# A change to a kernel

A Trainium2 kernel in raw Bass. Each change is traced through the code before it is run; then its result is given, and at the end why.

## The inputs

From the reference program:

~~~python
kernel_name = 'mk_adaln_d1_jaxref_r4_f8030c'
_drawn_inputs = setup_inputs
def setup_inputs(seed: int=0):
    np.random.seed(seed)
    _w = jnp.asarray
    def _L0_attn_setup():
        import jax, jax.numpy as jnp
        import numpy as np
        BATCH, SEQ, D_MODEL, D_STATE = (4, 1024, 512, 256)
        key = jax.random.key(seed)
        kx, kb, kc = jax.random.split(key, 3)
        x = jax.random.normal(kx, (BATCH, SEQ, D_MODEL), dtype=jnp.float32)
        B = jax.random.normal(kb, (D_STATE, D_MODEL), dtype=jnp.float32) * 0.01
        C = jax.random.normal(kc, (D_MODEL, D_STATE), dtype=jnp.float32) * 0.01
        D = jnp.zeros((D_MODEL,), dtype=jnp.float32)
        return {'x': x, 'B': B, 'C': C, 'D': D}
    _L0_attn_in = _L0_attn_setup()
    def _L0_ffn_setup():
        import jax, jax.numpy as jnp
        import numpy as np
        E = 8
        K = 2
        DIM = 512
        INTER = 352
        N_SHARED = 2
        STD = 0.02
        key = jax.random.key(seed)
        ks = jax.random.split(key, 9)
        B, S = (2, 512)
        return {'x': jax.random.normal(ks[0], (B, S, DIM), dtype=jnp.float32), 'gate_w': jax.random.normal(ks[1], (E, DIM), dtype=jnp.float32) * STD, 'router_bias': jnp.zeros((E,), dtype=jnp.float32), 'W1': jax.random.normal(ks[2], (E, DIM, INTER), dtype=jnp.float32) * STD, 'W3': jax.random.normal(ks[3], (E, DIM, INTER), dtype=jnp.float32) * STD, 'W2': jax.random.normal(ks[4], (E, INTER, DIM), dtype=jnp.float32) * STD, 'sw1': jax.random.normal(ks[5], (N_SHARED * INTER, DIM), dtype=jnp.float32) * STD, 'sw3': jax.random.normal(ks[6], (N_SHARED * INTER, DIM), dtype=jnp.float32) * STD, 'sw2': jax.random.normal(ks[7], (DIM, N_SHARED * INTER), dtype=jnp.float32) * STD}
    _L0_ffn_in = _L0_ffn_setup()
    _L0_c = _w((lambda *s: np.random.randn(*s).astype(np.float32) * 0.05)(1, 512))
    _L0_wmod = _w((lambda *s: np.random.randn(*s).astype(np.float32) * 0.05)(512, 6 * 512) * 512 ** (-0.5))
    _d = {'L0_attn_x': _L0_attn_in['x'], 'L0_attn_B': _L0_attn_in['B'], 'L0_attn_C': _L0_attn_in['C'], 'L0_attn_D': _L0_attn_in['D'], 'L0_ffn_gate_w': _L0_ffn_in['gate_w'], 'L0_ffn_router_bias': _L0_ffn_in['router_bias'], 'L0_ffn_W1': _L0_ffn_in['W1'], 'L0_ffn_W3': _L0_ffn_in['W3'], 'L0_ffn_W2': _L0_ffn_in['W2'], 'L0_ffn_sw1': _L0_ffn_in['sw1'], 'L0_ffn_sw3': _L0_ffn_in['sw3'], 'L0_ffn_sw2': _L0_ffn_in['sw2'], 'L0_c': _L0_c, 'L0_wmod': _L0_wmod}
    _x0 = _d['L0_attn_x']
    _d['L0_attn_x'] = jax.random.normal(jax.random.fold_in(jax.random.key(seed), 1), (1, 2048, 512), dtype=_x0.dtype)
    del _x0
    return _d
def setup_inputs(seed=0):
    import zlib
    import numpy as np
    out = dict(_drawn_inputs(seed))
    spreads = {'L0_attn_D': (0.0, 0.325), 'L0_ffn_router_bias': (0.0, 0.8)}
    factors = {'L0_attn_B': 6.532,
     'L0_attn_C': 6.521,
     'L0_ffn_gate_w': 8.0,
     'L0_ffn_W1': 7.96,
     'L0_ffn_W3': 7.806,
     'L0_ffn_W2': 7.794,
     'L0_ffn_sw1': 3.999,
     'L0_ffn_sw3': 3.911,
     'L0_ffn_sw2': 3.904}
    for name, (base, spread) in spreads.items():
        noise = np.random.default_rng([zlib.crc32(name.encode()), seed]).standard_normal(out[name].shape)
        drawn = base * np.exp(spread * noise) if base else spread * noise
        out[name] = jnp.asarray(drawn.astype(out[name].dtype))
    for name, factor in factors.items():
        out[name] = (out[name] * factor).astype(out[name].dtype)
    return out
~~~

## The kernel

This version passes the check below. Parts that the changes do not touch are left out, as marked.

~~~python
from contextlib import ExitStack
import concourse.bass as bass
from concourse import mybir
F32 = mybir.dt.float32
F32R = mybir.dt.float32r
BF16 = mybir.dt.bfloat16
I32 = mybir.dt.int32
U32 = mybir.dt.uint32
ALU = mybir.AluOpType
ACT = mybir.ActivationFunctionType
AX = mybir.AxisListType
P = 128
T, D, N, F, E = 2048, 512, 256, 352, 8
KD, KN = D // P, N // P
NT = T // P
NP = NT // 2
KF = -(-F // P)
FP = KF * P
UP = 2 * F
WSZ = KD * UP + KF * D
WDN = KD * UP
PIECES = [(0, WDN // 2), (WDN // 2, WDN), (WDN, WSZ)]
# ... lines 23 to 30 left out
BIG = 3.0e38
# ... lines 32 to 48 left out
def build(nc, x, ccol, wmod, bt, ct, dvec, gwt, rb, w_all, consts, out):
# ... lines 50 to 52 left out
    with ExitStack() as ctx:
        def sb(name, shape, dt=F32):
            return ctx.enter_context(nc.sbuf_tensor(name, shape, dt))
        def sem(name):
            return ctx.enter_context(nc.semaphore(name))
        bank = [ctx.enter_context(nc.psum_tensor(f"bank{i}", [P, 512], F32)) for i in range(8)]
# ... lines 59 to 61 left out
        ident = const("ident")
        tri_b = sb("tri_b", [P, P], BF16)
        ones_b = sb("ones_b", [P, P], BF16)
        x_all = sb("x_all", [P, NT, D])
        whi = sb("whi", [P, 2 * WSZ], F32R)
        wlo = sb("wlo", [P, 2 * WSZ], F32R)
        raw = sb("raw", [P, WSZ])
        mods = sb("mods", [P, 6, D])
        a12 = sb("a12", [P, 2, D])
        bhi = sb("bhi", [P, KD, N], F32R)
        blo = sb("blo", [P, KD, N], F32R)
        chi = sb("chi", [P, KN, D], F32R)
        clo = sb("clo", [P, KN, D], F32R)
        gw = sb("gw", [P, KD, E])
        rbias = sb("rbias", [P, E])
        cols = sb("cols", [P, 2, KD])
        bsa = sb("bsa", [P, KN])
# ... lines 79 to 83 left out
        tbuf = sb("tbuf", [P, 2, D])
        tmpa = sb("tmpa", [P, 2, D])
        h2 = sb("h2", [P, 2, D])
        thi = sb("thi", [P, KD, 2 * P], F32R)
        tlo = sb("tlo", [P, KD, 2 * P], F32R)
        st = sb("st", [P, KN, 2 * P])
        shi = sb("shi", [P, KN, 2 * P], F32R)
        slo = sb("slo", [P, KN, 2 * P], F32R)
        xtf = sb("xtf", [P, 2, D])
        bn1 = sb("bn1", [P, 2, 6])
        bn2 = sb("bn2", [P, 2, 6])
        mv1 = sb("mv1", [P, 2, 2])
# ... lines 96 to 98 left out
        rs1 = sb("rs1", [P, 2])
# ... lines 100 to 129 left out
        xbl = tlo[:, :, :].rearrange("p a b -> p (a b)").rearrange("p (b d) -> p b d", b=2)
# ... lines 131 to 134 left out
        xin = h2
        ybuf = tmpa
# ... lines 137 to 151 stand in the diff
        s_silb = sem("s_silb")
        s_mod = sem("s_mod")
        s_modc = sem("s_modc")
        s_colT = sem("s_colT")
        s_cols = sem("s_cols")
# ... lines 157 to 163 stand in the diff
        chain = sem("chain")
        pchain = sem("pchain")
        s_bn1, s_st1, s_rs1, s_ve1 = sem("s_bn1"), sem("s_st1"), sem("s_rs1"), sem("s_ve1")
        s_bn2, s_st2, s_rs2, s_ve2 = sem("s_bn2"), sem("s_st2"), sem("s_rs2"), sem("s_ve2")
        s_t = sem("s_t")
        s_tT = sem("s_tT")
        s_thi = sem("s_thi")
        s_tlo = sem("s_tlo")
        s_stp = sem("s_stp")
        s_tanh = sem("s_tanh")
        s_shi = sem("s_shi")
        s_slo = sem("s_slo")
        s_xa, s_xb, s_xd = sem("s_xa"), sem("s_xb"), sem("s_xd")
        s_at = sem("s_at")
        s_x1 = sem("s_x1")
# ... lines 179 to 194 left out
        for sec in "ASC":
            for n in ("xt", "xhi", "xlo", "up", "silu", "g", "gt", "ghi", "glo", "dn", "y", "idx"):
                q[sec, n] = sem(f"{n}_{sec}")
            q[sec, "xin"] = [sem(f"xin{j}_{sec}") for j in range(2)]
            q[sec, "ydma"] = [sem(f"ydma{j}_{sec}") for j in range(2)]
        s_gath = [sem(f"s_gath{j}") for j in range(2)]
# ... lines 201 to 206 stand in the diff
            with eng.Fori(5, NP) as it:
                body(it, 5, NP - 1)
            for it in range(NP, NP + 4):
                body(it, it, it)
# ... lines 211 to 222 left out
        def live(lag, lo, hi):
            return lo - lag >= 0 and hi - lag < NP
# ... lines 225 to 244 left out
        @block.sync
        def _(sp):
# ... lines 247 to 272 stand in the diff
            sp.dma_start(ys[SMIN * P:, :].rearrange("(s p) d -> p s d", p=P),
                         zrow[:, :].unsqueeze(1).to_broadcast([P, SMAX - SMIN, D])).then_inc(s_pad, 16)
            sp.dma_start(xs[E * R:, :], zrow[:, :]).then_inc(s_pad, 16)
            sp.wait_ge(s_mod, 6)
            for g in range(2, 4):
                tiles(g)
            def body(it, lo, hi):
                if live(3, lo, hi):
                    p = it - 3
                    left = value(sp, p * 64)
                    sp.wait_ge(s_nat, p * 16 + 16)
                    if is_last(lo):
                        sp.wait_ge(s_xd, NP)
                    elif lo > 3:
                        sp.wait_ge(s_scat, left)
                    sp.dma_start(hrow[is_last(lo)], hs[bass.ds(p * 2 * P, 2 * P), :].rearrange("(b p) d -> p b d", p=P)
                                 ).then_inc(s_hrow[is_last(lo)], 16)
                if live(2, lo, hi):
                    p = it - 2
                    sp.wait_ge(s_h2, p * 2 + 2)
                    sp.dma_start(hs[bass.ds(p * 2 * P, 2 * P), :].rearrange("(b p) d -> p b d", p=P),
                                 h2[:, :, :]).then_inc(s_nat, 16)
# ... lines 295 to 355 left out
        def _(pool):
# ... lines 357 to 376 left out
            def with_d(it, lo, hi):
                if live(1, lo, hi):
                    p = it - 1
                    pool.wait_ge(s_t, p * 2 + 2)
                    if lo > 1:
                        pool.wait_ge(s_xd, p)
                    for j in range(2):
                        pool.tensor_tensor(tmpa[:, j, :], tbuf[:, j, :], a12[:, 0, :], ALU.mult).then_inc(s_xa, 1)
                    pool.wait_ge(s_xa, p * 2 + 2)
                    for j in range(2):
                        pool.tensor_tensor(tmpa[:, j, :], tmpa[:, j, :], a12[:, 1, :], ALU.add).then_inc(s_xb, 1)
                    pool.wait_ge(s_xb, p * 2 + 2)
# ... lines 389 to 395 stand in the diff
                    pool.wait_ge(s_st2, p * 2 + 2)
                    pool.tensor_tensor(ve2[:, :], mv2[:, :, 1], eps_t[:, :], ALU.add).then_inc(s_ve2, 1)
                    pool.wait_ge(s_ve2, p + 1)
                    if lo > 2:
                        pool.wait_ge(s_h2, p * 2)
                    pool.tensor_tensor(rs2[:, :], ve2[:, :], mhalf[:, :], ALU.pow).then_inc(s_rs2, 1)
                if live(0, lo, hi):
                    pool.wait_ge(s_st1, it * 2 + 2)
                    pool.tensor_tensor(ve1[:, :], mv1[:, :, 1], eps_t[:, :], ALU.add).then_inc(s_ve1, 1)
                    pool.wait_ge(s_ve1, it + 1)
# ... lines 406 to 412 stand in the diff
                    fetch(0, WSZ, lambda: None)
                def scatter():
                    p = it - 3
                    landed, known = value(pool, p * 16 + 16), value(pool, p * KR + KR)
                    pool.wait_ge(s_fold, 1)
                    pool.wait_ge(s_hrow[is_last(lo)], 16 if is_last(lo) else landed)
                    pool.wait_ge(s_rt, known)
                    for j in range(2):
                        for k in range(2):
                            pool.indirect_dma_start(
                                xs[:, :], bass.IndirectOffsetOnAxis(ap=idx4[is_last(lo)][:, 2 * j + k:2 * j + k + 1],
                                                              axis=0),
                                hrow[is_last(lo)][:, j, :], None).then_inc(s_scat, 16)
                if live(3, lo, hi) and is_last(lo):
                    scatter()
                if live(3, lo, hi) and not is_last(lo):
                    scatter()
# ... lines 430 to 446 stand in the diff
            down_a = raw[:, WDN:WSZ].rearrange("p (m d) -> p m d", d=D)
            pool.tensor_tensor(down_a, down_a, mods[:, 5, :].unsqueeze(1).to_broadcast([P, KF, D]),
                               ALU.mult).then_inc(s_w2g, 1)
            iterations(pool, body, 3)
            def table(at, low_, high_):
                return pool.value_load(ti[0:1, bass.ds(at, 1)], min_val=low_, max_val=high_)
# ... lines 453 to 457 left out
            fetch(table(TB_ORDER + 1, 0, E), 0, lambda: pool.wait_ge(q["A", "dn"], NT))
# ... lines 459 to 487 left out
        def _(act):
            def hidden(p, j, lo):
                n = p * 2 + (j + 1)
                act.wait_ge(q["A", "up"], n)
                if lo > 3 or j:
                    act.wait_ge(q["A", "g"], p * 2 + j)
                act.activation(s1[:, :], bank[2][:, 0:F], ACT.Silu).then_inc(q["A", "silu"], 1)
                act.wait_ge(q["A", "gt"], n)
                if lo > 3 or j:
                    act.wait_ge(q["A", "dn"], p * 2 + j)
                act.activation(gth[:, :], bank[4 + j][:, 0:FP], ACT.Copy).then_inc(q["A", "ghi"], 1)
            def first_weights(k):
                a, b = PIECES[k]
                act.wait_ge(l_w0[k], 16)
# ... lines 502 to 520 stand in the diff
                    if lo > 3:
                        act.wait_ge(q["A", "up"], p * 2)
                        act.wait_ge(s_gate, p)
                    else:
                        act.wait_ge(s_gb, 1)
                    for j in range(2):
                        act.activation(xah[:, j, :], bank[4 + j][:, :], ACT.Copy).then_inc(q["A", "xhi"], 1)
                        act.activation(xtf[:, j, :], bank[4 + j][:, :], ACT.Copy).then_inc(s_xtf, 1)
                    act.wait_ge(s_gate, p + 1)
                    act.activation(sc[:, bass.ds(p * 2, 2), :],
                                   bank[7][:, 0:2 * E].rearrange("p (b e) -> p b e", b=2),
                                   ACT.Sigmoid).then_inc(s_sc, 1)
                    if lo == 3:
# ... lines 534 to 553 stand in the diff
                    hidden(it - 3, 1, lo)
            act.wait_ge(l_small, 32)
            act.activation(sil[:, :], c_in[:, :], ACT.Silu).then_inc(s_sil, 1)
# ... lines 557 to 571 stand in the diff
                act.activation(xbh[:, j, :], bank[j][:, :], ACT.Copy).then_inc(q["S", "xhi"], 1)
            def result(i, j, first):
# ... lines 574 to 576 left out
                act.activation(ybuf[:, j, :], bank[5 + j][:, :], ACT.Copy).then_inc(q["S", "y"], 1)
# ... lines 578 to 593 left out
            act.wait_ge(s_stp, NP)
# ... lines 595 to 599 left out
        def _(pe):
            def product(dst, pairs):
                n = len(pairs)
                for m, (ah, al, bh, bl) in enumerate(pairs):
                    pe.matmul(dst, ah, bh, start=(m == 0), stop=False)
                    pe.matmul(dst, ah, bl, start=False, stop=False)
# ... lines 606 to 634 stand in the diff
                return mm
            def up(sec, i, j, off, there=None):
                xh, xl = (xah, xal) if sec == "A" else (xbh, xbl)
                pe.wait_ge(q[sec, "xlo"], i * 2 + (j + 1))
                for m in range(KD):
                    a = slice(m * P, (m + 1) * P)
                    if there and m % (KD // 2) == 0:
                        pe.wait_ge(w_ready, there[m // (KD // 2)])
                    for h in range(2):
# ... lines 644 to 648 left out
                        mm = pe.matmul(dst, xl[:, j, a], wh, start=False, stop=(m == KD - 1))
                mm.then_inc(q[sec, "up"], 1)
            def down(sec, i, j, off, to, there=None):
# ... lines 652 to 654 left out
                for m in range(KF):
                    a = slice(m * P, (m + 1) * P)
                    w = off + (WDN + m * D)
                    wh, wl = whi[:, bass.ds(w, D)], wlo[:, bass.ds(w, D)]
# ... lines 659 to 661 left out
                    mm = pe.matmul(dst, gtl[:, a], wh, start=False, stop=(m == KF - 1))
                mm.then_inc(q[sec, "dn"], 1)
            def turn_g(dst):
# ... lines 665 to 703 stand in the diff
                    down("A", it - 4, 1, 0, 0)
                if is_last(lo):
                    last_tile()
                if live(3, lo, hi):
# ... lines 708 to 712 left out
                    for j in range(2):
                        for k in range(KD):
                            mm = pe.matmul(bank[7][:, j * E:(j + 1) * E], xtf[:, j, k * P:(k + 1) * P],
# ... lines 716 to 739 left out
                if live(3, lo, hi):
                    pe.wait_ge(s_xtf, (it - 3) * 2 + 2)
# ... lines 742 to 757 stand in the diff
                        ranks()
                if live(3, lo, hi):
                    p = it - 3
                    if lo > 3:
                        pe.wait_ge(q["A", "y"], (it - 4) * 2 + 1)
                    if lo == hi == 3:
                        pe.wait_ge(w_ready, NW)
# ... lines 765 to 779 stand in the diff
                transposes(bank[j], xin[:, j, :]).then_inc(q["S", "xt"], 1)
            off_b = [pe.alloc_register(f"off_b{j}") for j in range(2)]
            need_up = [pe.alloc_register(f"need_up{k}") for k in range(2)]
            need_dn = [pe.alloc_register(f"need_dn{j}") for j in range(2)]
            def look_up(n, j):
                pe.reg_mov(off_b[j], pe.value_load(ti[0:1, bass.ds(n + TB_OFF, 1)], min_val=0, max_val=WSZ))
                need = pe.value_load(ti[0:1, bass.ds(n + TB_NEED, 1)], min_val=NW, max_val=NW * (E + 1))
# ... lines 787 to 826 left out
        def _(dve):
            count = [0]
            def link(ins, wait=True):
                count[0] += 1
                ins.then_inc(chain, 1)
                if wait:
                    dve.wait_ge(chain, count[0])
            dve.wait_ge(l_small, 32)
            link(dve.tensor_copy(tri_b[:, :], const("tri")))
            link(dve.tensor_copy(ones_b[:, :], const("ones")))
# ... lines 837 to 848 stand in the diff
                dve.wait_ge(q["A", "silu"], n)
                if lo > 3 or j:
                    dve.wait_ge(q["A", "gt"], p * 2 + j)
                dve.tensor_tensor(gbuf[:, 0:F], s1[:, :], bank[3][:, 0:F], ALU.mult).then_inc(q["A", "g"], 1)
            def low_a(p, j, lo):
                dve.wait_ge(q["A", "ghi"], p * 2 + (j + 1))
                dve.tensor_tensor(gtl[:, :], bank[4 + j][:, 0:FP], gth[:, :].bitcast(F32),
                                  ALU.subtract).then_inc(q["A", "glo"], 1)
            def finish_a(p, j, lo):
                dve.wait_ge(q["A", "dn"], p * 2 + (j + 1))
                xt = x_all[:, bass.ds(p * 2 + j, 1), :].rearrange("p a d -> p (a d)")
                dve.tensor_tensor(xt, bank[j][:, :], xt, ALU.add).then_inc(q["A", "y"], 1)
            def route(it, lo, hi, *which):
# ... lines 862 to 867 left out
                for n in which:
                    if n == 0:
                        dve.wait_ge(s_sc, p + 1)
                        ins = dve.tensor_tensor(sel[:, :, :], sc[:, pair, :],
# ... lines 872 to 874 left out
                    if n in (1, 7):
                        ins = dve.tensor_reduce(rm[:, :], sel[:, :, :], AX.X, ALU.max)
                    if n in (2, 8):
                        ins = dve.tensor_tensor(ra[:, :, :], sel[:, :, :], of_both(rm), ALU.is_equal)
                    if n in (3, 9):
                        ins = dve.scalar_tensor_tensor(rc[:, :, :], ra[:, :, :], -float(E), io8, ALU.mult, ALU.add)
                    if n in (4, 10):
                        ins = dve.tensor_reduce(ri[:, :], rc[:, :, :], AX.X, ALU.min)
                    if n in (5, 11):
                        ins = dve.tensor_tensor(oh[n // 11][:, pair, :], io, of_both(ri), ALU.is_equal)
                    if n == 6:
                        ins = dve.scalar_tensor_tensor(sel[:, :, :], oh[0][:, pair, :], -BIG, sel[:, :, :],
                                                       ALU.mult, ALU.add)
                    if n == 12:
                        ins = dve.tensor_tensor(mask[:, :, :], oh[0][:, pair, :], oh[1][:, pair, :], ALU.add)
                    if n == 13:
                        dve.wait_ge(s_rank, p + 1)
                        ins = dve.tensor_tensor(rc[:, :, :], bank[7][:, 2 * E:4 * E].rearrange("p (t e) -> p t e", e=E),
                                                rbase[:, :].unsqueeze(1).to_broadcast([P, 2, E]), ALU.add)
                    if n == 14:
                        ins = dve.tensor_tensor(rbase[:, :], bank[7][:, 4 * E:5 * E], rbase[:, :], ALU.add)
# ... lines 896 to 906 left out
            S, J = SMAX, E + 2
# ... lines 908 to 919 left out
            done, used = (state[r0, S * E + n * J * E:S * E + (n + 1) * J * E].rearrange("o (s e) -> o s e", e=E)
# ... lines 921 to 943 left out
            def table_rest():
# ... lines 945 to 958 left out
                link(dve.tensor_reduce(tr[:, 1:1 + J], done, AX.X, ALU.add), False)
                link(dve.tensor_reduce(tr[:, 1 + J:1 + 2 * J], used, AX.X, ALU.add))
# ... lines 961 to 963 left out
            def first_weights(k):
                a, b = PIECES[k]
# ... lines 966 to 984 stand in the diff
                        dve.wait_ge(s_xtf, p * 2 + (j + 1))
                        dve.tensor_tensor(xal[:, j, :], bank[4 + j][:, :], xah[:, j, :].bitcast(F32),
                                          ALU.subtract).then_inc(q["A", "xlo"], 1)
                if live(2, lo, hi):
                    p = it - 2
                    dve.wait_ge(s_at, p + 1)
                    dve.wait_ge(s_xd, p + 1)
                    for j in range(2):
                        xt = x_all[:, bass.ds(p * 2 + j, 1), :].rearrange("p a d -> p (a d)")
# ... lines 994 to 1000 stand in the diff
                if live(2, lo, hi):
                    p = it - 2
                    done = value(dve, p * 2 + 2)
                    dve.wait_ge(l_small, 32)
                    dve.wait_ge(s_x1, done)
                    for j in range(2):
                        xt = x_all[:, bass.ds(p * 2 + j, 1), :].rearrange("p a d -> p (a d)")
                        dve.bn_stats(bn2[:, j, :], xt).then_inc(s_bn2, 1)
                if live(0, lo, hi):
                    done = value(dve, it * 2 + 2)
                    dve.wait_ge(l_small, 32)
# ... lines 1012 to 1017 stand in the diff
                    dve.wait_ge(s_bn2, done)
# ... lines 1019 to 1022 left out
                between(0)
                if live(3, lo, hi):
                    product_a(it - 3, 0, lo)
                between(1)
                if live(2, lo, hi):
                    p = it - 2
                    dve.wait_ge(s_st2, p * 2 + 2)
# ... lines 1030 to 1035 stand in the diff
                                                 ALU.subtract, ALU.mult).then_inc(s_u, 1)
                        between(2 + j)
                else:
                    between(2, 3)
                if live(4, lo, hi):
                    finish_a(it - 4, 1, lo)
# ... lines 1042 to 1047 stand in the diff
                        dve.scalar_tensor_tensor(h2[:, j, :], h2[:, j, :], rs2[:, j:j + 1], mods[:, 3, :],
                                                 ALU.mult, ALU.add).then_inc(s_h2, 1)
                        between(5 + j)
                else:
                    between(5, 6)
                if live(3, lo, hi) and not is_last(lo):
# ... lines 1054 to 1078 stand in the diff
                    table_rows()
                if lo == 3:
                    first_weights(2)
                if live(3, lo, hi):
                    product_a(it - 3, 1, lo)
                between(13, 14, 15)
                if live(3, lo, hi):
                    finish_a(it - 3, 0, lo)
                between(16)
                if live(3, lo, hi):
                    low_a(it - 3, 1, lo)
                between(17, 18, 19)
                if is_last(lo):
                    table_rest()
# ... lines 1093 to 1125 stand in the diff
            for g in range(2, 4):
                dve.wait_ge(l_x[g], 16)
            body(4, 4, 4)
            with dve.Fori(5, NP) as it:
                body(it, 5, NP - 1)
# ... lines 1131 to 1159 left out
            def finish(i, c, j):
                dve.wait_ge(q["S", "dn"], i * 2 + (j + 1))
                xt = x_all[:, bass.ds(c * 2 + j, 1), :].rearrange("p a d -> p (a d)")
# ... lines 1163 to 1187 left out
                dve.tensor_tensor(gbuf[:, 0:F], s1[:, :], bank[3][:, 0:F], ALU.mult).then_inc(q["S", "g"], 1)
# ... lines 1189 to 1262 left out
~~~

## The check

Each version is built for the chip and then run in the instruction-level simulator with its race detector on. The run must end, and the outputs must be finite and agree with the reference within bounds. A version can fail by a data race, a semaphore race, a deadlock, NaN or inf, wrong values, a read of memory that it has not written, or a refusal by the build. The simulator fills memory that was never written with NaN and refuses most reads of bytes that still belong to an earlier tile.

## Change 1, to the kernel above

~~~diff
--- before.py
+++ after.py
@@ -137,15 +137,16 @@
         hrow = [mods[:, 0:2, :], tmpa[:, :, :]]
         btr = xtf[:, :, :].rearrange("p b d -> p (b d)").rearrange("p (k n) -> p k n", k=KD)
         cga = h2
-        dbc = st[:, :, :].rearrange("p k n -> p (k n)")
+        dbc = a12[:, 1, :]
         silb = [gbuf[:, k * P:(k + 1) * P] for k in range(KF)] + [big3[:, 0:P]]
-        ring = [x_all[:, NT // 2 + r * KD:NT // 2 + (r + 1) * KD, :] for r in range(2)] + [
-            raw[:, r * KD * D:(r + 1) * KD * D].rearrange("p (k n) -> p k n", k=KD) for r in range(2)]
+        ring = [x_all[:, r:r + KD, :] for r in (NT // 2, NT // 2 + KD, KD)]
         l_small = sem("l_small")
         l_gate = sem("l_gate")
+        l_bt = sem("l_bt")
         l_attn = sem("l_attn")
         l_x = [sem(f"l_x{g}") for g in range(4)]
-        l_wm = [sem(f"l_wm{j}") for j in range(4)]
+        l_x23 = sem("l_x23")
+        l_wm = [sem(f"l_wm{j}") for j in range(3)]
         l_w0 = [sem(f"l_w0{k}") for k in range(NW)]
         s_w0 = sem("s_w0")
         s_sil = sem("s_sil")
@@ -157,7 +158,10 @@
         s_bsaT = sem("s_bsaT")
         s_ga, s_gb = sem("s_ga"), sem("s_gb")
         s_cga = sem("s_cga")
-        s_bhi = sem("s_bhi")
+        s_bhi, s_blo = sem("s_bhi"), sem("s_blo")
+        s_chi = sem("s_chi")
+        s_sign, s_abs = sem("s_sign"), sem("s_abs")
+        s_xu = sem("s_xu")
         s_fold = sem("s_fold")
         s_foldc = sem("s_foldc")
         s_a12 = sem("s_a12")
@@ -201,6 +205,7 @@
         s_c2, s_c3, s_c4 = sem("s_c2"), sem("s_c3"), sem("s_c4")
         block = ctx.enter_context(nc.Block())
         WM = [1, 0, 2, 4, 3, 5]
+        SLOT, LOADED, MBANK = [0, 1, 2, 0, 1, 0], [16, 16, 16, 32, 32, 48], [0, 1, 0, 1, 7, 4]
         def iterations(eng, body, first=0):
             for it in range(first, 5):
                 body(it, it, it)
@@ -247,26 +252,32 @@
             wm_v = wmod.rearrange("(k p) (j n) -> j p k n", p=P, j=6)
             x_v = x.rearrange("(g b p) d -> g p b d", b=4, p=P)
             def piece(i):
-                if i >= 4:
-                    sp.wait_ge(s_mod, i - 3)
-                sp.dma_start(ring[i % 4], wm_v[WM[i]]).then_inc(l_wm[i % 4], 16)
+                if i >= 3:
+                    sp.wait_ge(s_mod, [1, 2, 4][i - 3])
+                sp.dma_start(ring[SLOT[i]], wm_v[WM[i]]).then_inc(l_wm[SLOT[i]], 16)
             def tiles(g):
                 sp.dma_start(x_all[:, 4 * g:4 * g + 4, :], x_v[g]).then_inc(l_x[g], 16)
             sp.dma_start(c_in[:, :], ccol).then_inc(l_small, 16)
             sp.dma_start(cst[:, :], consts).then_inc(l_small, 16)
             piece(0)
+            sp.dma_start(x_all[:, 0:2, :], x_v[0][:, 0:2, :]).then_inc(l_x[0], 16)
             piece(1)
-            tiles(0)
+            sp.dma_start(x_all[:, 2:4, :], x_v[0][:, 2:4, :]).then_inc(l_x23, 16)
+            sp.dma_start(btr, bt).then_inc(l_bt, 16)
             piece(2)
-            sp.dma_start(btr, bt).then_inc(l_attn, 16)
+            sp.dma_start(cga[:, :, :], ct).then_inc(l_attn, 16)
             sp.dma_start(dbc, dvec.to_broadcast([P, D])).then_inc(l_attn, 16)
-            sp.dma_start(cga[:, :, :], ct).then_inc(l_attn, 16)
-            for i in range(3, 6):
-                piece(i)
-            sp.wait_ge(s_mod, 4)
-            for k, (a, b) in enumerate(PIECES):
+            piece(3)
+            def shared(k):
+                a, b = PIECES[k]
                 sp.dma_start(raw[:, a:b], w_all[SHARED_A * P:(SHARED_A + 1) * P, a:b]).then_inc(l_w0[k], 16)
+            shared(0)
+            shared(1)
+            piece(4)
+            sp.wait_ge(s_mod, 3)
             tiles(1)
+            piece(5)
+            shared(2)
             sp.dma_start(gw[:, :, :], gwt).then_inc(l_gate, 16)
             sp.dma_start(rbias[:, :], rb.to_broadcast([P, E])).then_inc(l_gate, 16)
             sp.wait_ge(pchain, 3)
@@ -389,7 +400,7 @@
                     xp = x_all[:, bass.ds(p * 2, 2), :]
                     pool.tensor_tensor(xp, xp, tmpa[:, :, :], ALU.add).then_inc(s_xd, 1)
             def body(it, lo, hi):
-                if lo > 1:
+                if lo > 2:
                     with_d(it, lo, hi)
                 if live(2, lo, hi):
                     p = it - 2
@@ -406,7 +417,7 @@
                     if lo > 0:
                         pool.wait_ge(s_t, it * 2)
                     pool.tensor_tensor(rs1[:, :], ve1[:, :], mhalf[:, :], ALU.pow).then_inc(s_rs1, 1)
-                if lo == 1:
+                if lo == 2:
                     with_d(it, lo, hi)
                 if lo == hi == 3:
                     pool.wait_ge(w_ready, NW)
@@ -430,17 +441,30 @@
                 if lo in (NP, NP + 1):
                     low(1, WSZ, [[0, 1], [2]][lo - NP])
             body(0, 0, 0)
+            pool.wait_ge(s_t, 2)
+            pool.wait_ge(s_modc, 1)
+            for j in range(2):
+                pool.tensor_tensor(tmpa[:, j, :], tbuf[:, j, :], mods[:, 1, :], ALU.mult).then_inc(s_xa, 1)
+            body(1, 1, 1)
+            pool.wait_ge(s_xa, 2)
+            pool.wait_ge(s_modc, 2)
+            for j in range(2):
+                pool.tensor_tensor(tmpa[:, j, :], tmpa[:, j, :], mods[:, 0, :], ALU.add).then_inc(s_xb, 1)
             pool.wait_ge(s_ga, 1)
-            pool.wait_ge(l_attn, 48)
+            pool.wait_ge(l_attn, 32)
             for n in range(KN):
                 pool.tensor_tensor(cga[:, n, :], cga[:, n, :], mods[:, 2, :], ALU.mult).then_inc(s_cga, 1)
             pool.tensor_tensor(a12[:, 0, :], dbc, mods[:, 2, :], ALU.mult).then_inc(s_a12, 1)
             pool.wait_ge(s_a12, 1)
+            pool.wait_ge(s_xb, 2)
+            for j in range(2):
+                pool.tensor_tensor(tmpa[:, j, :], tmpa[:, j, :], a12[:, 0, :], ALU.mult).then_inc(s_xu, 1)
+            pool.wait_ge(s_xu, 2)
+            pool.tensor_tensor(x_all[:, 0:2, :], x_all[:, 0:2, :], tmpa[:, :, :], ALU.add).then_inc(s_xd, 1)
             pool.tensor_tensor(a12[:, 1, :], a12[:, 0, :], mods[:, 0, :], ALU.mult).then_inc(s_a12, 1)
             pool.wait_ge(s_a12, 2)
             pool.tensor_tensor(a12[:, 0, :], a12[:, 0, :], mods[:, 1, :], ALU.mult).then_inc(s_a12, 1)
             pool.wait_ge(s_a12, 3)
-            body(1, 1, 1)
             body(2, 2, 2)
             pool.wait_ge(s_gb, 1)
             pool.wait_ge(l_w0[NW - 1], 16)
@@ -502,19 +526,30 @@
                 if k == NW - 1:
                     act.wait_ge(s_w2g, 1)
                 act.activation(whi[:, a:b], raw[:, a:b], ACT.Copy).then_inc(s_w0, 1)
+            def turned(p, lo):
+                act.wait_ge(s_tT, p + 1)
+                if lo > 1:
+                    act.wait_ge(s_stp, p)
+                for j in range(2):
+                    act.activation(thi[:, :, j * P:j * P + P],
+                                   bank[2 + j][:, :].rearrange("p (k m) -> p k m", k=KD),
+                                   ACT.Copy).then_inc(s_thi, 1)
+            def states(p, lo):
+                act.wait_ge(s_stp, p + 1)
+                if lo > 1:
+                    act.wait_ge(s_slo, p)
+                else:
+                    act.wait_ge(s_fold, 1)
+                for n in range(KN):
+                    act.activation(st[:, n, :], bank[6][:, n * 2 * P:(n + 1) * 2 * P], ACT.Tanh,
+                                   bias=bsa[:, n:n + 1]).then_inc(s_tanh, 1)
+                act.wait_ge(s_tanh, p * 2 + 2)
+                if lo > 1:
+                    act.wait_ge(s_at, p)
+                act.activation(shi[:, :, :], st[:, :, :], ACT.Copy).then_inc(s_shi, 1)
             def body(it, lo, hi):
                 if live(1, lo, hi):
-                    p = it - 1
-                    act.wait_ge(s_tT, p + 1)
-                    if lo > 1:
-                        act.wait_ge(s_stp, p)
-                    for j in range(2):
-                        act.activation(thi[:, :, j * P:j * P + P],
-                                       bank[2 + j][:, :].rearrange("p (k m) -> p k m", k=KD),
-                                       ACT.Copy).then_inc(s_thi, 1)
-                    if lo == 1:
-                        first_weights(0)
-                        first_weights(1)
+                    turned(it - 1, lo)
                 if live(3, lo, hi):
                     p = it - 3
                     act.wait_ge(s_h2T, p + 1)
@@ -534,20 +569,7 @@
                         first_weights(2)
                     hidden(p, 0, lo)
                 if live(1, lo, hi):
-                    p = it - 1
-                    act.wait_ge(s_stp, p + 1)
-                    if lo > 1:
-                        act.wait_ge(s_slo, p)
-                    else:
-                        act.wait_ge(s_fold, 1)
-                        act.wait_ge(s_a12, 1)
-                    for n in range(KN):
-                        act.activation(st[:, n, :], bank[6][:, n * 2 * P:(n + 1) * 2 * P], ACT.Tanh,
-                                       bias=bsa[:, n:n + 1]).then_inc(s_tanh, 1)
-                    act.wait_ge(s_tanh, p * 2 + 2)
-                    if lo > 1:
-                        act.wait_ge(s_at, p)
-                    act.activation(shi[:, :, :], st[:, :, :], ACT.Copy).then_inc(s_shi, 1)
+                    states(it - 1, lo)
                 if is_last(lo):
                     pad(act, E - PAD_ACT, E, s_pad_act)
                 if live(3, lo, hi):
@@ -557,15 +579,26 @@
             def modulation(i):
                 m = WM[i]
                 act.wait_ge(s_mod, i + 1)
-                act.activation(mods[:, m, :], bank[i % 2][:, :], ACT.Identity,
+                act.activation(mods[:, m, :], bank[MBANK[i]][:, :], ACT.Identity,
                                bias=const("ones")[:, 0:1] if m in (1, 4) else zrow[:, 0:1]).then_inc(s_modc, 1)
             act.wait_ge(pchain, 3)
-            for i in range(4):
-                modulation(i)
-            body(1, 1, 1)
+            def magnitude(i):
+                act.wait_ge(s_sign, 1 if i == 2 else 2)
+                act.activation(mods[:, WM[i], :], bank[MBANK[i]][:, :], ACT.Abs, scale=2.0).then_inc(s_abs, 1)
+            modulation(0)
+            modulation(1)
+            turned(0, 1)
+            magnitude(2)
+            states(0, 1)
+            act.wait_ge(s_cga, KN)
+            act.activation(chi[:, :, :], cga[:, :, :], ACT.Copy).then_inc(s_chi, 1)
+            modulation(3)
+            first_weights(0)
+            turned(1, 2)
+            first_weights(1)
             modulation(4)
-            body(2, 2, 2)
-            modulation(5)
+            states(1, 2)
+            magnitude(5)
             iterations(act, body, 3)
             def high(i, j):
                 act.wait_ge(q["S", "xt"], i * 2 + (j + 1))
@@ -606,29 +639,25 @@
                     mm = pe.matmul(dst, al, bh, start=False, stop=(m == n - 1))
                 return mm
             def modulation(i):
-                pe.wait_ge(l_wm[i % 4], 16 * (i // 4 + 1))
-                if i >= 2:
-                    pe.wait_ge(s_modc, i - 1)
+                pe.wait_ge(l_wm[SLOT[i]], LOADED[i])
                 for k in range(KD):
-                    mm = pe.matmul(bank[i % 2][:, :], silb[k], ring[i % 4][:, k, :],
+                    mm = pe.matmul(bank[MBANK[i]][:, :], silb[k], ring[SLOT[i]][:, k, :],
                                    start=(k == 0), stop=(k == KD - 1))
                 mm.then_inc(s_mod, 1)
-            pe.wait_ge(s_silb, KD)
-            for i in range(3):
-                modulation(i)
-            pe.wait_ge(s_modc, 2)
-            for j in range(2):
-                for k in range(KD):
-                    mm = pe.transpose(bank[4 + j][:, k * P:(k + 1) * P], mods[:, j, k * P:(k + 1) * P], ident)
-            mm.then_inc(s_colT, 1)
-            modulation(3)
-            pe.wait_ge(s_cols, 1)
-            pe.wait_ge(l_attn, 48)
-            for n in range(KN):
-                for k in range(KD):
-                    mm = pe.matmul(bank[6][:, n:n + 1], btr[:, k, n * P:(n + 1) * P],
-                                   cols[:, 0, k:k + 1], start=(k == 0), stop=(k == KD - 1))
-            mm.then_inc(s_bsaT, 1)
+            def turn_columns():
+                pe.wait_ge(s_modc, 2)
+                for j in range(2):
+                    for k in range(KD):
+                        mm = pe.transpose(bank[4 + j][:, k * P:(k + 1) * P], mods[:, j, k * P:(k + 1) * P], ident)
+                mm.then_inc(s_colT, 1)
+            def state_bias():
+                pe.wait_ge(s_cols, 2)
+                pe.wait_ge(l_bt, 16)
+                for n in range(KN):
+                    for k in range(KD):
+                        mm = pe.matmul(bank[5][:, n:n + 1], btr[:, k, n * P:(n + 1) * P],
+                                       cols[:, 0, k:k + 1], start=(k == 0), stop=(k == KD - 1))
+                mm.then_inc(s_bsaT, 1)
             def transposes(dst, src):
                 for k in range(KD):
                     mm = pe.transpose(dst[:, k * P:(k + 1) * P], src[:, k * P:(k + 1) * P], ident)
@@ -665,39 +694,51 @@
                 for m in range(KF):
                     mm = pe.transpose(dst[:, m * P:(m + 1) * P], gbuf[:, m * P:(m + 1) * P], ident)
                 return mm
+            def turn_t(p, lo):
+                pe.wait_ge(s_t, p * 2 + 2)
+                if lo > 1:
+                    pe.wait_ge(s_tlo, p * 2)
+                if lo > 3:
+                    pe.wait_ge(q["A", "g"], (p - 3) * 2 + 2)
+                for j in range(2):
+                    mm = transposes(bank[2 + j], tbuf[:, j, :])
+                mm.then_inc(s_tT, 1)
+            def states(p, lo):
+                pe.wait_ge(s_thi, p * 2 + 2)
+                pe.wait_ge(s_tlo, p * 2 + 2)
+                if lo > 1:
+                    pe.wait_ge(s_tanh, p * 2)
+                for n in range(KN):
+                    t = slice(n * P, (n + 1) * P)
+                    mm = product(bank[6][:, n * 2 * P:(n + 1) * 2 * P],
+                                 [(bhi[:, k, t], blo[:, k, t], thi[:, k, :], tlo[:, k, :]) for k in range(KD)])
+                mm.then_inc(s_stp, 1)
+            def attention(p, lo):
+                pe.wait_ge(s_slo, p + 1)
+                if lo > 2:
+                    pe.wait_ge(s_x1, p * 2)
+                if lo > 3:
+                    pe.wait_ge(q["A", "y"], (p - 2) * 2 + 1)
+                for j in range(2):
+                    t = slice(j * P, (j + 1) * P)
+                    mm = product(bank[j][:, :], [(shi[:, n, t], slo[:, n, t], chi[:, n, :], clo[:, n, :])
+                                                 for n in range(KN)])
+                mm.then_inc(s_at, 1)
             def body(it, lo, hi):
                 if live(1, lo, hi):
-                    p = it - 1
-                    pe.wait_ge(s_t, p * 2 + 2)
-                    if lo > 1:
-                        pe.wait_ge(s_tlo, p * 2)
-                    if lo > 3:
-                        pe.wait_ge(q["A", "g"], (it - 4) * 2 + 2)
-                    for j in range(2):
-                        mm = transposes(bank[2 + j], tbuf[:, j, :])
-                    mm.then_inc(s_tT, 1)
+                    turn_t(it - 1, lo)
                 if live(3, lo, hi):
                     p = it - 3
                     pe.wait_ge(s_h2, p * 2 + 2)
                     if lo > 3:
                         pe.wait_ge(q["A", "glo"], p * 2)
+                    else:
+                        pe.wait_ge(s_gb, 1)
                     for j in range(2):
                         mm = transposes(bank[4 + j], h2[:, j, :])
                     mm.then_inc(s_h2T, 1)
                 if live(2, lo, hi):
-                    p = it - 2
-                    pe.wait_ge(s_slo, p + 1)
-                    if lo > 2:
-                        pe.wait_ge(s_x1, p * 2)
-                    if lo == 3:
-                        pe.wait_ge(s_modc, 6)
-                    if lo > 3:
-                        pe.wait_ge(q["A", "y"], (it - 4) * 2 + 1)
-                    for j in range(2):
-                        t = slice(j * P, (j + 1) * P)
-                        mm = product(bank[j][:, :], [(shi[:, n, t], slo[:, n, t], chi[:, n, :], clo[:, n, :])
-                                                     for n in range(KN)])
-                    mm.then_inc(s_at, 1)
+                    attention(it - 2, lo)
                 def last_tile():
                     if lo > 4:
                         pe.wait_ge(q["A", "y"], (it - 4) * 2)
@@ -742,16 +783,7 @@
                     pe.wait_ge(q["A", "g"], (it - 3) * 2 + 1)
                     turn_g(bank[4]).then_inc(q["A", "gt"], 1)
                 if live(1, lo, hi):
-                    p = it - 1
-                    pe.wait_ge(s_thi, p * 2 + 2)
-                    pe.wait_ge(s_tlo, p * 2 + 2)
-                    if lo > 1:
-                        pe.wait_ge(s_tanh, p * 2)
-                    for n in range(KN):
-                        t = slice(n * P, (n + 1) * P)
-                        mm = product(bank[6][:, n * 2 * P:(n + 1) * 2 * P],
-                                     [(bhi[:, k, t], blo[:, k, t], thi[:, k, :], tlo[:, k, :]) for k in range(KD)])
-                    mm.then_inc(s_stp, 1)
+                    states(it - 1, lo)
                 if live(3, lo, hi):
                     up("A", it - 3, 1, 0)
                     if not is_last(lo):
@@ -765,15 +797,27 @@
                     down("A", p, 0, 0, 0)
                     pe.wait_ge(q["A", "g"], p * 2 + 2)
                     turn_g(bank[5]).then_inc(q["A", "gt"], 1)
-            pe.wait_ge(s_fold, 1)
-            body(1, 1, 1)
+            pe.wait_ge(s_silb, KD)
+            modulation(0)
+            modulation(1)
+            turn_t(0, 1)
+            turn_columns()
+            modulation(2)
+            state_bias()
+            pe.wait_ge(s_blo, 1)
+            states(0, 1)
+            pe.wait_ge(s_modc, 2)
+            modulation(3)
+            turn_t(1, 2)
+            pe.wait_ge(s_foldc, 1)
+            pe.wait_ge(s_ga, 1)
+            pe.wait_ge(s_modc, 3)
+            attention(0, 2)
             modulation(4)
-            pe.wait_ge(s_foldc, 1)
-            pe.wait_ge(s_modc, 5)
+            states(1, 2)
+            pe.wait_ge(s_modc, 4)
+            modulation(5)
             pe.wait_ge(l_gate, 32)
-            body(2, 2, 2)
-            pe.wait_ge(s_x1, 2)
-            modulation(5)
             iterations(pe, body, 3)
             def turn(i, j):
                 pe.wait_ge(q["S", "xin"][j], i * 16 + 16)
@@ -837,12 +881,13 @@
             dve.wait_ge(s_sil, 1)
             for k in range(KD):
                 dve.tensor_scalar(silb[k], const("ones"), sil[:, k:k + 1], None, ALU.mult).then_inc(s_silb, 1)
-            def guard(m, t, done):
-                g, t1, t2 = mods[:, m, :], t[:, 0, :], t[:, 1, :]
-                link(dve.tensor_scalar(t1, g, 0.0, 2.0, ALU.is_ge, ALU.mult))
-                link(dve.scalar_tensor_tensor(t2, g, -1.0, g, ALU.mult, ALU.max))
-                link(dve.tensor_scalar(t2, t2, 0.25, None, ALU.max))
-                dve.scalar_tensor_tensor(g, t1, -1.0, t2, ALU.add, ALU.mult).then_inc(done, 1)
+            def guard(i, sign, done):
+                g, m = bank[MBANK[i]][:, :], mods[:, WM[i], :]
+                dve.wait_ge(s_mod, i + 1)
+                dve.tensor_scalar(sign, g, 0.0, 0.5, ALU.is_ge, ALU.subtract).then_inc(s_sign, 1)
+                dve.wait_ge(s_sign, 1 if i == 2 else 2)
+                dve.wait_ge(s_abs, 1 if i == 2 else 2)
+                dve.scalar_tensor_tensor(m, m, 0.5, sign, ALU.max, ALU.mult).then_inc(done, 1)
             io, io8 = (const(n).rearrange("p (t e) -> p t e", e=E) for n in ("io", "io8"))
             def product_a(p, j, lo):
                 n = p * 2 + (j + 1)
@@ -966,19 +1011,34 @@
                 dve.wait_ge(s_w0, k + 1)
                 dve.tensor_tensor(wlo[:, a:b], raw[:, a:b], whi[:, a:b].bitcast(F32),
                                   ALU.subtract).then_inc(w_ready, 1)
+            def turned_low(p, lo):
+                dve.wait_ge(s_thi, p * 2 + 2)
+                if lo > 1:
+                    dve.wait_ge(s_stp, p)
+                for j in range(2):
+                    t = slice(j * P, (j + 1) * P)
+                    dve.tensor_tensor(tlo[:, :, t], bank[2 + j][:, :].rearrange("p (k m) -> p k m", k=KD),
+                                      thi[:, :, t].bitcast(F32), ALU.subtract).then_inc(s_tlo, 1)
+            def normalise(it, lo, after=lambda j: None):
+                dve.wait_ge(s_rs1, it + 1)
+                if lo > 0:
+                    dve.wait_ge(s_tT, it)
+                    dve.wait_ge(s_xa, it * 2)
+                for j in range(2):
+                    xt = x_all[:, bass.ds(it * 2 + j, 1), :].rearrange("p a d -> p (a d)")
+                    dve.tensor_scalar(tbuf[:, j, :], xt, mv1[:, j, 0:1], rs1[:, j:j + 1],
+                                      ALU.subtract, ALU.mult).then_inc(s_t, 1)
+                    after(j)
+            def states_low(p):
+                dve.wait_ge(s_shi, p + 1)
+                dve.tensor_tensor(slo[:, :, :], st[:, :, :], shi[:, :, :].bitcast(F32),
+                                  ALU.subtract).then_inc(s_slo, 1)
             def body(it, lo, hi):
                 def between(*which):
                     if not is_last(lo):
                         route(it, lo, hi, *which)
-                if live(1, lo, hi):
-                    p = it - 1
-                    dve.wait_ge(s_thi, p * 2 + 2)
-                    if lo > 1:
-                        dve.wait_ge(s_stp, p)
-                    for j in range(2):
-                        t = slice(j * P, (j + 1) * P)
-                        dve.tensor_tensor(tlo[:, :, t], bank[2 + j][:, :].rearrange("p (k m) -> p k m", k=KD),
-                                          thi[:, :, t].bitcast(F32), ALU.subtract).then_inc(s_tlo, 1)
+                if live(1, lo, hi) and lo > 1:
+                    turned_low(it - 1, lo)
                 if live(3, lo, hi):
                     p = it - 3
                     for j in range(2):
@@ -994,7 +1054,7 @@
                         dve.tensor_tensor(xt, bank[j][:, :], xt, ALU.add).then_inc(s_x1, 1)
                 if live(0, lo, hi):
                     if lo < 4:
-                        dve.wait_ge(l_x[lo // 2], 16)
+                        dve.wait_ge([l_x[0], l_x23, l_x[1], l_x[1]][lo], 16)
                     for j in range(2):
                         xt = x_all[:, bass.ds(it * 2 + j, 1), :].rearrange("p a d -> p (a d)")
                         dve.bn_stats(bn1[:, j, :], xt).then_inc(s_bn1, 1)
@@ -1012,6 +1072,8 @@
                     dve.wait_ge(s_bn1, done)
                     for j in range(2):
                         dve.bn_aggr(mv1[:, j, :], bn1[:, j, :]).then_inc(s_st1, 1)
+                    if lo == 1:
+                        return
                 if live(2, lo, hi):
                     done = value(dve, (it - 2) * 2 + 2)
                     dve.wait_ge(l_small, 32)
@@ -1030,6 +1092,8 @@
                     if lo > 2:
                         dve.wait_ge(s_h2T, p)
                         dve.wait_ge(s_nat, p * 16)
+                    else:
+                        dve.wait_ge(s_modc, 3)
                     for j in range(2):
                         xt = x_all[:, bass.ds(p * 2 + j, 1), :].rearrange("p a d -> p (a d)")
                         dve.scalar_tensor_tensor(h2[:, j, :], xt, mv2[:, j, 0:1], mods[:, 4, :],
@@ -1042,6 +1106,9 @@
                 between(4)
                 if live(2, lo, hi):
                     p = it - 2
+                    if lo == 2:
+                        first_weights(1)
+                        dve.wait_ge(s_modc, 4)
                     dve.wait_ge(s_rs2, p + 1)
                     dve.wait_ge(s_u, p * 2 + 2)
                     for j in range(2):
@@ -1054,25 +1121,11 @@
                     low_a(it - 3, 0, lo)
                 between(7, 8)
                 if live(0, lo, hi):
-                    dve.wait_ge(s_rs1, it + 1)
-                    if lo > 0:
-                        dve.wait_ge(s_tT, it)
-                        dve.wait_ge(s_xa, it * 2)
-                    for j in range(2):
-                        xt = x_all[:, bass.ds(it * 2 + j, 1), :].rearrange("p a d -> p (a d)")
-                        dve.tensor_scalar(tbuf[:, j, :], xt, mv1[:, j, 0:1], rs1[:, j:j + 1],
-                                          ALU.subtract, ALU.mult).then_inc(s_t, 1)
-                        between(9 + 2 * j, 10 + 2 * j)
+                    normalise(it, lo, lambda j: between(9 + 2 * j, 10 + 2 * j))
                 else:
                     between(9, 10, 11, 12)
-                if lo == 1:
-                    first_weights(0)
-                    first_weights(1)
                 if live(1, lo, hi):
-                    p = it - 1
-                    dve.wait_ge(s_shi, p + 1)
-                    dve.tensor_tensor(slo[:, :, :], st[:, :, :], shi[:, :, :].bitcast(F32),
-                                      ALU.subtract).then_inc(s_slo, 1)
+                    states_low(it - 1)
                 if is_last(lo):
                     route(it, lo, hi, *range(13, KR))
                     low_a(it - 3, 0, lo)
@@ -1093,33 +1146,37 @@
             body(0, 0, 0)
             link(dve.tensor_copy(rbase[:, :], const("eoff")))
             link(dve.tensor_copy(ti[:, TB_PAR:TB_PAR + E + 4], const("par")[0:1, :]))
+            body(1, 1, 1)
             dve.wait_ge(s_colT, 1)
             for j in range(2):
                 cv = bank[4 + j][:, :].rearrange("p (k m) -> p k m", k=KD)[:, :, 0]
-                ins = dve.tensor_copy(cols[:, j, :], cv)
-                ins.then_inc(s_cols, 1) if j == 0 else link(ins)
-            dve.wait_ge(l_attn, 48)
+                dve.tensor_copy(cols[:, j, :], cv).then_inc(s_cols, 1)
+            dve.wait_ge(s_cols, 2)
+            dve.wait_ge(l_bt, 16)
             for k in range(KD):
                 dve.tensor_scalar(bhi[:, k, :], btr[:, k, :], cols[:, 1, k:k + 1], None, ALU.mult).then_inc(s_bhi, 1)
+            turned_low(0, 1)
+            dve.wait_ge(s_bhi, KD)
             for k in range(KD):
-                dve.wait_ge(s_bhi, k + 1)
-                dve.scalar_tensor_tensor(blo[:, k, :], btr[:, k, :], cols[:, 1, k:k + 1],
-                                         bhi[:, k, :].bitcast(F32), ALU.mult, ALU.subtract)
-            dve.wait_ge(s_modc, 3)
-            guard(2, tmpa, s_ga)
+                ins = dve.scalar_tensor_tensor(blo[:, k, :], btr[:, k, :], cols[:, 1, k:k + 1],
+                                               bhi[:, k, :].bitcast(F32), ALU.mult, ALU.subtract)
+            ins.then_inc(s_blo, 1)
+            guard(2, mods[:, 5, :], s_ga)
             dve.wait_ge(s_bsaT, 1)
-            dve.tensor_copy(bsa[:, :], bank[6][:, 0:KN]).then_inc(s_fold, 1)
-            dve.wait_ge(s_fold, 1)
+            dve.tensor_copy(bsa[:, :], bank[5][:, 0:KN]).then_inc(s_fold, 1)
+            normalise(1, 1)
+            dve.wait_ge(s_chi, 1)
             dve.wait_ge(s_cga, KN)
-            link(dve.tensor_copy(chi[:, :, :], cga[:, :, :]))
             dve.tensor_tensor(clo[:, :, :], cga[:, :, :], chi[:, :, :].bitcast(F32), ALU.subtract).then_inc(s_foldc, 1)
-            body(1, 1, 1)
+            states_low(0)
+            first_weights(0)
             dve.wait_ge(s_foldc, 1)
             dve.wait_ge(l_gate, 32)
-            dve.wait_ge(s_modc, 5)
             body(2, 2, 2)
-            dve.wait_ge(s_modc, 6)
-            guard(5, xtf, s_gb)
+            dve.wait_ge(s_bsaT, 1)
+            dve.wait_ge(s_blo, 1)
+            dve.wait_ge(s_ga, 1)
+            guard(5, xtf[:, 0, :], s_gb)
             dve.wait_ge(s_gb, 1)
             link(dve.memset(gbuf[:, F:FP], 0.0))
             body(3, 3, 3)
~~~

### Trace

1. Hunks in order.
- Names: `dbc` moves from `st` to `a12[:, 1, :]`. `ring` becomes three slots: x_all[8:12], [12:16], [4:8]. New semaphores are `l_bt`, `l_x23`, `s_blo`, `s_chi`, `s_sign`, `s_abs`, `s_xu`; new tables are SLOT, LOADED, MBANK.
- SP: the loads are reordered and x group 0 is split over `l_x[0]` and `l_x23`. `l_attn` now totals 32.
- Pool: `with_d` for pair 0 is written out by hand; the late call moves to lo==2.
- ACT: `turned`, `states` and `magnitude` are split out; ACT now writes `chi`.
- PE: modulations use banks 0, 1, 0, 1, 7, 4; the state bias moves to bank 5; the prologue is interleaved.
- DVE: `guard` reads PSUM, `normalise`, `turned_low` and `states_low` are split out, and body(1) returns early.

2. Ring reuse. Could a weight load land on a slot still being read? piece 3 (slot 0) waits `s_mod`>=1, piece 4 (slot 1) >=2, piece 5 (slot 0) >=4, which is modulation(3), slot 0's second reader. `tiles(1)` overwrites x_all[4:8] after `sp.wait_ge(s_mod, 3)`, the end of modulation(2). `tiles(2)` and `tiles(3)` wait for 6. PE waits on `l_wm[0]` at 16, 32, 48, and each load is issued only after the previous value was consumed, so no wait can be met by a mixture. By the Trainium skill, matmuls complete in program order, so one increment on the last is sound.

3. Load counts. `l_attn` gets cga and dbc, 32, and Pool waits 32. btr has its own `l_bt`, which DVE and PE both await. DVE's list `[l_x[0], l_x23, l_x[1], l_x[1]][lo]` matches pairs 0 to 3.

4. `s_modc` now ends at 4: m=1, 0, 4, 3 in ACT order. Does any printed wait still ask for 5 or 6? PE's and DVE's old waits are all removed; those left are 1 to 4. Pool's >=1 precedes reading mods[1] and >=2 mods[0]. DVE's >=3 precedes mods[4] and >=4 mods[3]. Each value names the right write.

5. PSUM banks.
- Bank 0: modulation(2) follows `s_modc`>=2 in `turn_columns`. attention(0) follows `s_ga`>=1; the guard's last operation follows `s_abs`, so both readers are done.
- Bank 1: modulation(3) follows `s_modc`>=2, and attention(0) follows >=3.
- Bank 5: `state_bias` follows `s_cols`>=2. Its DVE copy precedes `s_gb`, which PE awaits before the lo==3 transposes.
- Bank 7: modulation(4) is evacuated at `s_modc`>=4, awaited before modulation(5).
- Bank 4: modulation(5) comes after `s_cols`, and its readers end before `s_gb`.
- Do ACT and DVE read bank 0 or bank 4 at once in `guard`? `act.wait_ge(s_sign, ...)` keeps ACT until the DVE read has completed.

6. Guard values. sign = (g>=0) - 0.5 = ±0.5, and m = max(|2g|, 0.5)*sign = ±max(|g|, 0.25). The old form gave (2·[g>=0] - 1)*max(|g|, 0.25). They are equal, and scaling by 2 and 0.5 is exact. Sign for gate 2 sits in mods[5]; ACT overwrites mods[5] after `s_sign`>=2, and DVE waited `s_ga` before that sign operation. Sign for gate 5 sits in xtf, where btr was: `s_bsaT` and `s_blo` cover its readers. ACT writes xtf at lo==3 only after `s_gb`.

7. Pool pair 0. (t*mods1 + mods0)*(D*gate) equals t*a12[0] + a12[1]. Each stage waits on the last: `s_xa` 2, `s_xb` 2, `s_a12` 1, `s_xu` 2. Is dbc overwritten early? a12[1] is written after `s_a12`>=1, which ends the read of dbc. a12[0] is rewritten after `s_xu`>=2 and `s_a12`>=2. with_d at it=2 has p=1: `s_t`>=4, `s_xd`>=1, then `s_xa` reaches 4. `s_xd` totals 1+7 = 8 = NP.

8. DVE early pieces. body(1) skips `turned_low`, runs statistics and returns. bn_aggr overwrites mv1; Pool's read of pair 0 finished before `s_rs1`>=1, already awaited, and the DVE read of mv1 is earlier on the same strict FIFO, with chained copies completed between. normalise(1,1) waits `s_rs1`>=2, `s_tT`>=1, `s_xa`>=2, so tbuf has no reader left.

9. Moved reads. `chi` is written by ACT after `s_cga`>=KN; DVE subtracts after `s_chi`; PE waits `s_foldc`, which follows both. h2 (cga) is overwritten in body(2) after those. `blo` carries one increment on its last write; the earlier writes precede it in the FIFO. `st` no longer holds dbc, so dropping ACT's `s_a12` wait exposes nothing.

10. Bodies split by pair. thi for pair 1 follows `s_stp`>=1, and tlo likewise. Banks 2 and 3 are rewritten after `s_tlo`>=2. Bank 6 for pair 1 follows `s_tanh`>=2. shi for pair 1 follows `s_at`>=1; slo for pair 1 is written after DVE's `s_at`>=1 in body(2).

11. Deadlock question, run down the queues. PE: mod 0, 1, turn_t(0) (`s_t` 2 from body(0)), columns, mod 2, bias, states(0). The last needs `s_blo`, `s_thi` and `s_tlo`; ACT turned(0,1) needs only `s_tT` 1. DVE guard(2) needs `s_mod` 3 and ACT magnitude(2), which directly follows turned(0,1). ACT states(0) needs `s_stp` 1 and `s_fold`, both reachable. Pool's cga needs `s_ga`; Pool body(1) needs `s_st1` 4 from DVE body(1), already run. PE mod 3 needs piece 3; turn_t(1) needs normalise(1), which precedes DVE's `s_chi` wait. ACT modulation(3) precedes first_weights(0), so DVE's `s_w0` 1 arrives.

12. Continuing: attention(0) needs `s_slo` 1, `s_foldc` and `s_modc` 3. DVE body(2) needs `s_thi` 4, `s_at` 1, `s_xd` 1, then `s_w0` 2 and `s_modc` 4; ACT gives these before states(1,2), and PE mod 4 follows attention(0) directly. normalise(2) needs `s_rs1` 3 and `s_xa` 4: Pool's body(2) passes `s_st2` 2 and `s_st1` 6, both earlier in DVE's queue, and `s_t` 4. states_low(1) needs `s_shi` 2, whose chain needs PE states(1) with `s_tlo` 4, given at the head of body(2). `l_gate` hangs only on `s_mod`>=4. mod 5 then feeds guard(5) and magnitude(5). No cycle appears.

13. silb: gbuf and `big3` hold it until modulation(5); the memset of gbuf[:, F:FP] follows `s_gb`, which follows `s_mod`>=6. The left-out users of `big3` cannot be judged here.

14. Ident before its load? PE's first wait, `s_silb`, follows DVE's `l_small` 32. Operands: ACT Abs and DVE compares read PSUM, which is allowed; no GpSimd operand is in PSUM.

15. Weighing: no fault was found. The riskiest new access is attention(0) writing banks 0 and 1, recently modulation banks, closed by `pe.wait_ge(s_ga, 1)` and `pe.wait_ge(s_modc, 3)`. The forecast is a pass, with residual risk in the left-out lines.

Verdict before the run: it passes the check (chance of passing: 85 in 100).

### Result

The version passed the check. It also gave the right result on a Trainium2 chip.

## Why change 1 passed

A near version failed with a data race:

~~~text
PsumBankConflict: PSUM bank conflict (core 0): Activation READ(bank0) and the earlier DVE READ(bank0) both use PSUM bank 0, partitions 0-31, and nothing orders them: the earlier instruction is DVE instruction #31 and engine Activation is only synchronized with DVE instructions through #12.
Prior Instruction I-5069 : DVE TensorScalarPtr wait:S[s_mod]>=3 out=[dt.float32@mods_set+2560:[[3072, 128], [1, 512]]] in=[dt.float32@bank0_set:[[512, 128], [1, 512]], 0, 0.5] op0=AluOpType.is_ge reverse0=False op1=AluOpType.subtract reverse1=False apply_transpose=False is_tensor_scalar_addr=False is_scalar_tensor_tensor=False is_tensor_tensor_scan=False negate_second_output=False  update:S[chain]++1
[cut]
~~~

From that version to this one:

~~~diff
--- before.py
+++ after.py
@@ -161,5 +161,5 @@
         s_bhi, s_blo = sem("s_bhi"), sem("s_blo")
         s_chi = sem("s_chi")
-        s_abs = sem("s_abs")
+        s_sign, s_abs = sem("s_sign"), sem("s_abs")
         s_xu = sem("s_xu")
         s_fold = sem("s_fold")
@@ -584,5 +584,5 @@
             act.wait_ge(pchain, 3)
             def magnitude(i):
-                act.wait_ge(s_mod, i + 1)
+                act.wait_ge(s_sign, 1 if i == 2 else 2)
                 act.activation(mods[:, WM[i], :], bank[MBANK[i]][:, :], ACT.Abs, scale=2.0).then_inc(s_abs, 1)
             modulation(0)
@@ -885,5 +885,6 @@
                 g, m = bank[MBANK[i]][:, :], mods[:, WM[i], :]
                 dve.wait_ge(s_mod, i + 1)
-                link(dve.tensor_scalar(sign, g, 0.0, 0.5, ALU.is_ge, ALU.subtract))
+                dve.tensor_scalar(sign, g, 0.0, 0.5, ALU.is_ge, ALU.subtract).then_inc(s_sign, 1)
+                dve.wait_ge(s_sign, 1 if i == 2 else 2)
                 dve.wait_ge(s_abs, 1 if i == 2 else 2)
                 dve.scalar_tensor_tensor(m, m, 0.5, sign, ALU.max, ALU.mult).then_inc(done, 1)
~~~

The easiest place to break was `guard` with `magnitude`: for gate 2 both DVE and ACT read bank 0, the result of modulation(2). In the near version ACT waited `act.wait_ge(s_mod, i + 1)`, and DVE waited the same `s_mod` value, so the two reads could overlap. DVE's `s_abs` wait stood only before its later operation. The message names exactly that pair: "Activation READ(bank0) and the earlier DVE READ(bank0)", with the DVE side `wait:S[s_mod]>=3` and `update:S[chain]++1`, a semaphore ACT did not await.

Here the DVE comparison carries `.then_inc(s_sign, 1)` and ACT waits `act.wait_ge(s_sign, 1 if i == 2 else 2)`. The increment sits on the reading instruction itself, which by the Trainium skill's PSUM page fires on completion, so ACT starts after DVE's read has ended. DVE's final operation reads `mods` and `sign`, not the bank. Gate 5 uses the same pair on bank 4, with values 2.

The rule comes from the message and the PSUM page: two engines on one bank and quadrant collide, reads against reads included. PE rewrites bank 0 in attention(0) only after `pe.wait_ge(s_ga, 1)`, which follows both reads.

The trace in hindsight. The forecast was right. Step 5 decided it: it asked "Do ACT and DVE read bank 0 or bank 4 at once" and closed with the `s_sign` wait, the very line the near version lacked. Step 15 ranked attention(0) on banks 0 and 1 as the riskiest access; the near run shows the read pair in the guard was the place that broke. The pass settles the ordering and deadlock questions of steps 2 to 12 for the simulator; the right result on the chip is a separate finding. Step 13 left the other users of `big3` open because their lines are left out; the pass shows no fault there.

To carry over. When a gate is computed straight from a PSUM bank by two engines, check that one engine's read is ordered after the other's, as here by a semaphore on the reading instruction; a shared wait on the producing matmul does not order the two reads.
